# A change to a kernel

A Trainium2 kernel in raw Bass. Each change is traced through the code before it is run; then its result is given, and at the end why.

## The inputs

From the reference program:

~~~python
kernel_name = 'mk_adj_preln_d2_adj_r2_3a23d5'
_drawn_inputs = setup_inputs
def setup_inputs(seed: int=0):
    np.random.seed(seed)
    _w = jnp.asarray
    def _rec_inputs():
        import jax
        import jax.numpy as jnp
        _gk = jax.random.key(seed)
        x = -0.000929 + 1 * jax.random.normal(jax.random.fold_in(_gk, 1), (4096, 128), jnp.float32)
        _a = jax.random.bernoulli(jax.random.fold_in(_gk, 2), 0.00390625, (4096, 4096))
        _a = jnp.logical_or(_a, jnp.eye(4096, dtype=bool))
        _af = _a.astype(jnp.float32)
        adj = _af
        return (x, adj)
    x, adj = _rec_inputs()
    def _L0_gnn_setup():
        import jax, jax.numpy as jnp
        import numpy as np
        N, DIN, DOUT = (4096, 128, 128)
        NEG = -9000000000000000.0
        ALPHA = 0.2
        key = jax.random.key(seed)
        kx, ka, kw, ks, kr = jax.random.split(key, 5)
        X = jax.random.normal(kx, (N, DIN), dtype=jnp.float32)
        A = (jax.random.uniform(ka, (N, N)) < 0.01).astype(jnp.float32)
        A = A.at[jnp.arange(N), jnp.arange(N)].set(1.0)
        lim_w = float(np.sqrt(6.0 / (DIN + DOUT)))
        W = jax.random.uniform(kw, (DOUT, DIN), jnp.float32, -lim_w, lim_w)
        b = jnp.zeros((DOUT,), jnp.float32)
        lim_a = float(np.sqrt(6.0 / (DOUT + 1)))
        a_s = jax.random.uniform(ks, (DOUT, 1), jnp.float32, -lim_a, lim_a)
        a_r = jax.random.uniform(kr, (DOUT, 1), jnp.float32, -lim_a, lim_a)
        return {'X': X, 'A': A, 'W': W, 'b': b, 'a_s': a_s, 'a_r': a_r}
    _L0_gnn_all = _L0_gnn_setup()
    _L0_gnn_in = {k: v for k, v in _L0_gnn_all.items() if k in ('W', 'b', 'a_s', 'a_r')}
    del _L0_gnn_all
    def _L1_gnn_setup():
        import jax, jax.numpy as jnp
        import numpy as np
        N, D = (4096, 128)
        EDGE_PROB = 0.005
        COS_EPS = 1e-08
        key = jax.random.key(seed)
        kx, ka = jax.random.split(key)
        x = jax.random.normal(kx, (N, D), dtype=jnp.float32)
        adj = (jax.random.uniform(ka, (N, N)) < EDGE_PROB).astype(jnp.float32)
        return {'t': jnp.float32(0.0), 'x': x, 'adj': adj, 'alpha': jnp.float32(0.5), 'beta': jnp.float32(1.0)}
    _L1_gnn_all = _L1_gnn_setup()
    _L1_gnn_in = {k: v for k, v in _L1_gnn_all.items() if k in ('t', 'alpha', 'beta')}
    del _L1_gnn_all
    return {'x': x, 'adj': adj, 'L0_gnn_W': _L0_gnn_in['W'], 'L0_gnn_b': _L0_gnn_in['b'], 'L0_gnn_a_s': _L0_gnn_in['a_s'], 'L0_gnn_a_r': _L0_gnn_in['a_r'], 'L1_gnn_t': _L1_gnn_in['t'], 'L1_gnn_alpha': _L1_gnn_in['alpha'], 'L1_gnn_beta': _L1_gnn_in['beta']}
def setup_inputs(seed=0):
    import zlib
    import numpy as np
    out = dict(_drawn_inputs(seed))
    spreads = {'L0_gnn_b': (0.0, 0.1)}
    factors = {}
    for name, (base, spread) in spreads.items():
        noise = np.random.default_rng([zlib.crc32(name.encode()), seed]).standard_normal(out[name].shape)
        drawn = base * np.exp(spread * noise) if base else spread * noise
        out[name] = jnp.asarray(drawn.astype(out[name].dtype))
    for name, factor in factors.items():
        out[name] = (out[name] * factor).astype(out[name].dtype)
    return out
~~~

## The kernel

This version passes the check below. Parts that the changes do not touch are left out, as marked.

~~~python
import math
from collections import namedtuple
from contextlib import ExitStack
from itertools import takewhile
import concourse.bass as bass
from concourse import mybir
ALU = mybir.AluOpType
ACT = mybir.ActivationFunctionType
F32 = mybir.dt.float32
F16 = mybir.dt.float16
BF16 = mybir.dt.bfloat16
U8 = mybir.dt.uint8
# ... lines 13 to 15 left out
P = 128
# ... lines 17 to 19 left out
HN_SCALE = 256.0
# ... lines 21 to 24 left out
Y_SCALE = 8.0
# ... lines 26 to 33 left out
def gat_then_cosine_diffusion(nc, x, adjT, WT, params, out):
    N, D = x.shape
    T = N // P
    CW = 1024
    C = N // CW
    R = CW // P
    HW = CW // 2
    RH = R // 2
    A = D + 1
# ... lines 43 to 47 left out
    assert D == P and N == C * CW
# ... lines 49 to 52 left out
    def wait(engine, semaphore, value):
        if not (isinstance(value, int) and value <= 0):
            engine.wait_ge(semaphore, value)
    with ExitStack() as ctx:
# ... lines 57 to 60 left out
        adj8 = sb("adj8", [P, NT, CW], U8)
        stage_words = sb("stage", [P, 4 * CW + 8])
        stage = stage_words[:, 0:4 * CW].rearrange("p (k i) -> p k i", i=CW)
# ... lines 64 to 66 left out
        wt = sb("wt", [P, 2, CW])
        degs = sb("degs", [P, 2, HW], U16)
        degb = sb("degb", [P, CW], BF16)
        ident = sb("ident", [P, P])
# ... lines 71 to 89 left out
        (C_RMAX, C_RTOP, C_M8R, C_M2R, C_PBS, C_BAS, C_EMA, C_SIG, C_MSIG,
         C_BSC, C_NB, C_E0, C_AS, C_T, C_BND, C_TAU, C_NPBS, C_ISIG) = range(18)
        def col(k):
            return sc[:, k:k + 1]
# ... lines 94 to 104 left out
        h0T = late[:, 0:T * D]
        h0 = late[:, T * D:2 * T * D].rearrange("p (t d) -> p t d", d=D)
# ... lines 107 to 117 left out
        alpha, beta = wk[:, 3 * P + 2:3 * P + 3], wk[:, 3 * P + 3:3 * P + 4]
        brow = wk[:, 3 * P + 4:4 * P + 5]
        wtr = wk[:, 4 * P + 8:4 * P + 8 + HA]
        rs = wk[:, 6 * P:6 * P + 2 * T].rearrange("p (t a) -> p t a", a=2)
        adj_words = flat(adj8[:, :, :]).bitcast(I32).rearrange("p (n i) -> p n i", i=CW // 4)
        degw = flat(degs[:, :, :]).bitcast(I32).rearrange("p (k i) -> p k i", k=2)
        dh = flat(stage[:, :, :]).bitcast(F16).rearrange("p (t k d) -> p t k d", k=2, d=D)
        fin = stage_words[:, 2 * CW:2 * CW + R * A].rearrange("p (r a) -> p r a", a=A)
        Y_BUFFERS = 3
        def ybuf(s):
            w = (0, CW, 2 * CW + R * A)[s % Y_BUFFERS]
            return stage_words[:, w:w + CW].bitcast(F16).rearrange("p (k i) -> p k i", k=2)
        hnT = flat(gbuf[:, :, :])[:, 0:2 * N].rearrange("p (k i) -> p k i", k=2)
        hn = flat(degs[:, :, :]).bitcast(F16).rearrange("p (k t d) -> p k t d", k=2, d=D)
        hsum = ident[:, :]
        tot = degb[:, :].bitcast(F32)[:, 0:A]
        hparts = wt[:, 1, :].bitcast(F16).rearrange("p (k t d) -> p k t d", k=2, d=D)
        ps = ctx.enter_context(nc.psum_tensor("ps", [P, 8, 512], F32))
        def area(k):
            return flat(ps[:, 2 * k:2 * k + 2, :])
        def z_area(z):
            return area((z + 1) % 2)
# ... lines 140 to 144 left out
        cbp = area(3)
        def h_acc(q, r):
            b, o = divmod(r, BK)
            return ps[:, H_BANK[q] + b, o * HA:(o + 1) * HA]
        def h_accs(q, k, n):
            return ps[:, H_BANK[q] + k, 0:n * HA].rearrange("p (r a) -> p r a", a=HA)
        D_BANKS = ((0, 1), (6, 7))
# ... lines 152 to 235 left out
        masks16 = nc.dram_tensor("masks16", [len(S_STEPS) - R, P, CW], F16, kind="Internal").ap()
# ... lines 237 to 245 left out
        c_placed = sem("c_placed")
# ... lines 247 to 251 left out
        wprod_kept = sem("wprod_kept")
# ... lines 253 to 257 left out
        h0_ready = [sem(f"h0_ready{q}") for q in range(C)]
        rs_ready = sem("rs_ready")
        diag_ready = sem("diag_ready")
        bias_kept = sem("bias_kept")
# ... lines 262 to 264 left out
        h0T_ready = sem("h0T_ready")
        H_psum = sem("H_psum")
        H_kept = sem("H_kept")
# ... lines 268 to 278 left out
        scal_ready = sem("scal_ready")
        g_ready = sem("g_ready")
        c_ready = sem("c_ready")
# ... lines 282 to 321 left out
        sums_ready = sem("sums_ready")
        sums_kept = sem("sums_kept")
        out_ready = sem("out_ready")
        stored = sem("stored")
        xt = x.rearrange("(t p) d -> p t d", p=P)
        ot = out.rearrange("(t p) d -> p t d", p=P)
        at = adjT.rearrange("(t p) (c i) -> c t p i", p=P, i=CW)
        POW_LN0 = [q + 1 for q in range(C)]
        def POW_DIS(c):
            return C + 2 * c + 1
        def POW_LN1(c):
            return C + 2 * c + 2
        POW_NORM = (3 * C + 1, 3 * C + 2)
        QUARTER_TURNS = ((0, 0), (1, 0), (0, 1), (1, 1), (0, 2), (0, 3), (1, 2), (1, 3))
# ... lines 336 to 343 stand in the diff
        G_PARTS = [(0, 2), (2, R)] + [(q * R, (q + 1) * R) for q in range(1, C)]
        def wait_loaded(engine, m):
            engine.wait_ge(adj_loaded[m % LOADS], 16 * (m // LOADS + 1))
        block = ctx.enter_context(nc.Block())
        @block.sync
        def _(sp):
            sp.dma_start(par_sb, params).then_inc(w_loaded, 16)
            sp.dma_start(wtr[:, 0:D], WT).then_inc(w_loaded, 16)
            for q in range(C):
                sp.dma_start(res[:, q * R:(q + 1) * R, :], xt[:, q * R:(q + 1) * R, :]).then_inc(x_loaded[q], 16)
            for sub in range(2 * C):
                sp.wait_ge(hn_split, sub + 1)
                for k in range(2):
                    sp.dma_start_transpose(
# ... lines 358 to 360 left out
            for o, st in enumerate(X_STEPS):
                ct, rows = st.t // R, slice(st.c * CW, (st.c + 1) * CW)
# ... lines 363 to 368 left out
                wait(sp, y_whole, X_AFTER[o] + 1)
# ... lines 370 to 379 left out
        def _(pool):
            pool.memset(ident[:, :], 0.0).then_inc(consts_ready, 1)
# ... lines 382 to 387 left out
            pool.affine_select(out=ident[:, :], in_=ident[:, :], compare_op=ALU.not_equal, fill=1.0, base=0,
# ... lines 389 to 408 left out
            def make_G(part, t0, t1):
                product, high = H32[:, t0:t1, 0:D], gbuf[:, t0:t1, 0:D]
                nc.gpsimd.tensor_tensor(product, product, gs[:, t0:t1].unsqueeze(2).broadcast_to([P, t1 - t0, D]),
                                        ALU.mult).then_inc(g_step, 1)
                pool.wait_ge(g_step, 2 * part + 1)
                nc.gpsimd.tensor_copy(high, product).then_inc(g_step, 1)
                pool.wait_ge(g_step, 2 * part + 2)
                nc.gpsimd.tensor_tensor(gbuf[:, t0:t1, A:A + D], product, high, ALU.subtract).then_inc(g_ready, 1)
            def count_edges(c, k):
                m = c * TP + k
                wait_loaded(pool, m)
                if k == 1:
                    wait(pool, degb_ready, c)
                    before = adj_words[:, 2 * m - 2:2 * m, :]
                else:
                    pool.wait_ge(count_step, c * (TP - 1) + k - 1)
# ... lines 425 to 434 stand in the diff
                pool.wait_ge(bias_step, c + 1)
                w = slice(c * R, (c + 1) * R)
                nc.gpsimd.tensor_tensor(res[:, w, :], res[:, w, :], h1[:, w, :], ALU.add).then_inc(att_added, 1)
            for c in range(C):
                for k in range(TP):
                    m = c * TP + k
                    if m + LOADS < NT // 2:
                        if m + LOADS == (NT - T - 25) // 2:
# ... lines 443 to 448 stand in the diff
                            make_G(part, t0, t1)
                    if k >= 1:
# ... lines 451 to 457 stand in the diff
                    if c >= 1 and k == 12:
                        power(POW_LN1(c - 1), rstd, 0, chunk_cols[c - 1])
            def widen_masks(st):
                pool.dma_start(masks16[st.o - R:st.o - R + 4], at[st.c, st.t:st.t + 4]).then_inc(masks_widened, 16)
            AT_ONCE = 5
            for st in S_STEPS[R:R + 4 * AT_ONCE:4]:
                widen_masks(st)
            power(POW_DIS(C - 1), dis, 1, chunk_cols[C - 1])
            power(POW_LN1(C - 1), rstd, 0, chunk_cols[C - 1])
            power(POW_NORM[0], invn, 2, slice(0, T - R))
            power(POW_NORM[1], invn, 2, chunk_cols[C - 1])
            def load_mask(st):
                if st.o >= R + MASKS:
                    pool.wait_ge(y_whole, S_STEPS[st.o - MASKS].s + 1)
# ... lines 472 to 493 left out
        def _(act):
            def normalize(dst, t):
                return nc.scalar.activation(dst, res[:, t, :], ACT.Relu, bias=nmr[:, t:t + 1], scale=rstd[:, t:t + 1])
            act.wait_ge(w_loaded, 16 * 2)
            nc.scalar.activation(abs_w, wtr[:, 0:D], ACT.Abs).then_inc(abs_ready, 1)
            act.wait_ge(wprod_ready, 1)
            nc.scalar.activation(wtr[:, D:A], ps[:, 7, 128:129], ACT.Copy).then_inc(wprod_kept, 1)
            nc.scalar.activation(brow[:, D:A], ps[:, 7, 130:131], ACT.Copy).then_inc(wprod_kept, 1)
            nc.scalar.activation(col(C_BAS), ps[:, 7, 131:132], ACT.Copy).then_inc(wprod_kept, 1)
            nc.scalar.activation(wtr[:, A:HA], ps[:, 7, 0:1], ACT.Copy).then_inc(wprod_kept, 1)
            nc.scalar.activation(col(C_EMA), alpha, ACT.Exp, scale=-1.0).then_inc(scal_ready, 1)
            def norm0(q):
                act.wait_ge(nmr_ready, q + 1)
                for t in range(q * R, (q + 1) * R):
                    ins = nc.scalar.activation(h0[:, t, :], res[:, t, :], ACT.Relu, bias=nmr[:, t:t + 1])
                ins.then_inc(h0_ready[q], 1)
# ... lines 510 to 516 stand in the diff
                    ins = nc.scalar.activation(h0[:, t, :], ident[:, :], ACT.Copy, scale=rs[:, t, 1:2])
                ins.then_inc(diag_ready, 1)
            norm0(0)
            keep_h0T(0)
            norm0(1)
            keep_h0T(2)
            keep_h0T(1)
# ... lines 524 to 530 stand in the diff
                    act.wait_ge(c_ready, 2)
                nc.scalar.activation(c_full(q), area(S_AREA[q]), ACT.Relu, bias=col(C_PBS),
                                     scale=1 - SLOPE).then_inc(c_step, 1)
            def c_exp(q):
                act.wait_ge(c_step, LOW_C[q] - 2)
                nc.scalar.activation(c_full(q), c_full(q), ACT.Exp, scale=-1.0).then_inc(c_step, 1)
                act.wait_ge(c_step, LOW_C[q] - 1)
                nc.scalar.activation(halves(cb[:, q * CW:(q + 1) * CW])[:, 1, :], c_full(q), ACT.Copy,
                                     scale=P_SCALE * BELOW).then_inc(c_step, 1)
            def place_c(q):
                act.wait_ge(c_ready, q + 2)
                wait(act, p_ready, q * T)
                nc.scalar.activation(cbp, cb[:, q * CW:(q + 1) * CW], ACT.Copy).then_inc(c_placed, 1)
            halves_of = [slice(f * HW, (f + 1) * HW) for f in range(2)]
# ... lines 545 to 547 left out
            nc.scalar.activation(c_full(0)[:, h0w], area(0)[:, h0w], ACT.Relu, bias=col(C_PBS),
                                 scale=1 - SLOPE).then_inc(first_c, 1)
            act.wait_ge(shift_ready, 2)
            nc.scalar.activation(vj[:, :], rs[:, :, 0], ACT.Exp, bias=col(C_M8R),
                                 scale=1 - SLOPE).then_inc(vg_ready, 1)
            act.wait_ge(first_c, 1)
            nc.scalar.activation(c_full(0)[:, h0w], c_full(0)[:, h0w], ACT.Exp, scale=-1.0).then_inc(first_c, 1)
            nc.scalar.activation(gj[:, :], rs[:, :, 0], ACT.Exp, bias=col(C_M2R), scale=SLOPE).then_inc(vg_ready, 1)
            act.wait_ge(first_limit, 1)
            nc.scalar.activation(c_full(0)[:, h1w], c_full(0)[:, h1w], ACT.Exp, bias=col(C_NPBS),
                                 scale=-1.0).then_inc(first_c, 1)
            act.wait_ge(first_c, 3)
            nc.scalar.activation(halves(cb[:, halves_of[1]])[:, 1, :], c_full(0)[:, halves_of[1]], ACT.Copy,
                                 scale=P_SCALE * BELOW).then_inc(first_c, 1)
            for f, w in enumerate(halves_of):
# ... lines 563 to 568 stand in the diff
            act.wait_ge(diag_ready, C)
            nc.scalar.activation(ident[:, :], brow[:, 0:D], ACT.Copy).then_inc(bias_kept, 1)
            c_exp(1)
            c_exp(2)
            c_rectify(3, C)
            c_exp(3)
            def norm1(c, rows=range(R)):
                act.wait_ge(nmr_ready, 3 + c)
                for r in rows:
                    ins = normalize(h1[:, c * R + r, :], c * R + r)
                if R - 1 in rows:
                    ins.then_inc(h1_ready, 1)
            def dis_h(q, rows=range(R)):
                act.wait_ge(pow_done, POW_DIS(q))
                for r in rows:
                    t = q * R + r
                    ins = nc.scalar.activation(dh[:, t, 0, :], h1[:, t, :], ACT.Copy, scale=dis[:, t:t + 1])
                if R - 1 in rows:
                    ins.then_inc(dh_hi, 1)
            def squares(q):
# ... lines 589 to 591 left out
                for t in range(R):
                    squared = dh[:, q * R + t, 1, :] if q < C - 1 else area(2)[:, t * D:(t + 1) * D]
# ... lines 594 to 596 left out
            def scale_attention(c):
                act.wait_ge(den_ready, c + 1)
                for r in range(R):
                    ins = nc.scalar.activation(h1[:, c * R + r, :], acc(first_bank(c), r, D), ACT.Copy,
                                               scale=rden[:, r:r + 1])
                ins.then_inc(att_scaled, 1)
            def row_sums(c):
                act.wait_ge(att_added, c + 1)
                for r in range(R):
                    ins = nc.scalar.activation(h1[:, c * R + r, :], res[:, c * R + r, :], ACT.Copy, scale=-1.0 / D,
# ... lines 607 to 609 left out
                for r in range(R):
                    ins = nc.scalar.activation(h1[:, c * R + r, :], res[:, c * R + r, :], ACT.Square,
                                               bias=mv[:, 0, r, 0:1], accum_out=mv[:, 0, r, 1:2])
# ... lines 613 to 625 left out
            def make_hn(c, hf):
                wait(act, hnT_turned, 32 * (2 * c + hf))
                for t in range(RH):
                    tile = c * R + hf * RH + t
                    ins = nc.scalar.activation(hn[:, 0, t, :], row(h1, tile), ACT.Copy, scale=invn[:, tile:tile + 1])
                ins.then_inc(hn_ready, 1)
            def high_hp(c):
                wait(act, hp_ready, c)
                nc.scalar.activation(hparts[:, 0, :, :], h1[:, bass.ds(c * R, R), :], ACT.Copy,
# ... lines 635 to 653 left out
            def expo(z):
# ... lines 655 to 663 left out
                nc.scalar.activation(qbuf(z), z_area(z), ACT.Exp, bias=col(C_NB), scale=col(C_BSC)).then_inc(q_ready, 1)
            def y_high(st):
                act.wait_ge(y_ready, st.o + 1)
                wait(act, y_used, st.s + 1 - Y_BUFFERS)
                nc.scalar.activation(ybuf(st.s)[:, 0, :], qbuf(st.z), ACT.Copy).then_inc(yhi_ready, 1)
            def u_high(st):
# ... lines 670 to 673 left out
                elif st.o >= R:
                    act.wait_ge(y_ready, R)
                nc.scalar.activation(ubuf(st.o)[:, :, 0, :], blocks(qbuf(st.z)), ACT.Identity,
                                     bias=col(C_T)).then_inc(uhi_ready, 1)
            def widen_edges(st):
                if before(XM_BUFFER, st.o) is not None:
                    act.wait_ge(y_whole, X_STEPS[before(XM_BUFFER, st.o)].s + 1)
                elif XM_BUFFER[st.o] >= 2:
                    act.wait_ge(y_whole, S_STEPS[-1].s + 1)
                nc.scalar.activation(xmask(st.o), adj8[:, st.n, :], ACT.Copy).then_inc(xmask_ready, 1)
# ... lines 684 to 694 left out
            if Z_STEPS[-1].kind == "P":
                y_high(Z_STEPS[-1])
        @block.tensor
        def _(pe):
            pe.wait_ge(w_loaded, 16 * 2)
            pe.matmul(ps[:, 7, 0:P], w_sb, as_sb, start=True, stop=True)
            pe.matmul(ps[:, 7, 128:129], w_sb, ar_as[:, 0:1], start=True, stop=True)
            pe.matmul(ps[:, 7, 130:132], bc_sb, ar_as, start=True, stop=True).then_inc(wprod_ready, 1)
            pe.wait_ge(consts_ready, 7)
            pe.wait_ge(abs_ready, 1)
            pe.matmul(ps[:, 6, 0:D], ones[:, :], abs_w, start=True, stop=True).then_inc(l1_psum, 1)
            def keep_clock(n, b):
                for _ in range(n):
                    pe.matmul(ps[:, b, 0:P], ones16[:, :], ones16[:, :], start=True, stop=True)
# ... lines 709 to 728 stand in the diff
                mm.then_inc(H_psum, 1)
            def scores(q, parts=range(CW // 512)):
                pe.wait_ge(diag_ready, DIAGS.index(q) + 1)
                for f in parts:
                    mm = pe.matmul(ps[:, 2 * S_AREA[q] + f, :], ones[:, :],
                                   flat(h0[:, q * R + f * RH:q * R + (f + 1) * RH, :]), start=True, stop=True)
                if CW // 512 - 1 in parts:
                    mm.then_inc(s_psum, 1)
            keep_clock(70, 3)
            turn_h0(0)
            keep_clock(14, 3)
            project(0)
# ... lines 741 to 748 stand in the diff
            pe.wait_ge(rmax_part, 1)
            pe.transpose(ps[0:1, 7, 256:256 + P], col(C_RMAX), ident[:, :]).then_inc(rmax_row, 1)
            scores(0, (1,))
# ... lines 752 to 763 stand in the diff
                    n = c * T + t
                    pe.wait_ge(p_ready, 2 * k0 + n + 1)
                    low, high = (halves(weights(n))[:, k, :] for k in range(HALVES))
                    G = row(gbuf, 2 * k0 + t)
                    for r in range(R):
                        w = slice(r * P, (r + 1) * P)
                        pe.matmul(acc(fb, r, A), high[:, w], G[:, 0:A],
                                  start=t == 0 and isinstance(k0, int) and r % BK == 0, stop=False,
                                  skip_group_check=True)
                        pe.matmul(acc(fb, r, A), high[:, w], G[:, A:2 * A], start=False, stop=False,
                                  skip_group_check=True)
                        mm = pe.matmul(acc(fb, r, A), low[:, w], G[:, 0:A], start=False, stop=False,
                                       skip_group_check=True)
                    mm.then_inc(p_used, 1)
            def attend_three(c, k, k0=0):
                for m in range(k, k + 3):
                    attend(c, m, k0)
            def degrees(c):
                pe.wait_ge(degb_ready, c + 1)
                for r in range(R):
                    mm = pe.matmul(deg_cols(first_bank(c))[:, r:r + 1], degb[:, r * P:(r + 1) * P], onesb[:, 0:1],
                                   start=r == 0, stop=r == R - 1, skip_group_check=True)
                mm.then_inc(deg_psum, 1)
            for c in range(C):
                if c == 0:
                    pe.wait_ge(ones_weighed, 1)
                    pe.wait_ge(g_ready, 1)
                    pe.wait_ge(c_step, 1)
                    attend(0, 0)
# ... lines 793 to 798 stand in the diff
                        if q == C - 1:
                            pe.wait_ge(c_step, 2)
                            scores(q)
                    pe.wait_ge(g_ready, len(G_PARTS))
                    done = 4 + 3 * (C - 2)
                else:
                    if c == 1:
                        pe.wait_ge(c_step, 3 * C - 5)
                    else:
                        pe.wait_ge(att_scaled, c - 1)
                    for k in range(4):
                        attend(c, k)
                        if k == 0:
                            degrees(c - 1)
# ... lines 813 to 819 left out
            def diffuse(c, hf, t):
# ... lines 821 to 823 left out
                for r in range(RH):
                    mm = pe.matmul(ps[:, D_BANKS[hf][r // 2], (r % 2) * 2 * D:(r % 2 + 1) * 2 * D],
                                   edges[:, r * P:(r + 1) * P], dh[:, t, :, :].rearrange("p k d -> p (k d)"),
                                   start=t == 0 and r % 2 == 0, stop=t == T - 1, skip_group_check=True)
                if t == T - 1:
                    mm.then_inc(d_psum[hf], 1)
                elif last(c) and hf == 1 and t in (R - 1, 2 * R - 1):
                    mm.then_inc(dh_passed, 1)
# ... lines 832 to 842 left out
            def cosine(st):
                z = st.z
                wait(pe, q_ready, z - 1)
# ... lines 846 to 849 left out
                for a, b in ((0, 0), (0, 1), (1, 0)):
                    for f in range(CW // 512):
                        mm = pe.matmul(z_area(z)[:, f * 512:(f + 1) * 512], hnT[:, a, st.t * P:(st.t + 1) * P],
                                       hnT[:, b, st.c * CW + f * 512:st.c * CW + (f + 1) * 512],
                                       start=(a, b) == (0, 0), stop=a == 1, skip_group_check=True)
                mm.then_inc(z_ready, 1)
            def weigh(st):
                first, last = st.s % T == 0, st.s % T == T - 1
                pe.wait_ge(y_whole, st.s + 1)
                for r in range(R):
                    if st.s == 0 and r == 2 * BK:
                        pe.wait_ge(d_free[1], C)
                    if first and r % BK == 0:
                        wait(pe, sums_kept, ((st.c - 1) * len(BANKS) + r // BK + 1) if st.c >= 1 else 0)
# ... lines 864 to 867 left out
                    mm = pe.matmul(acc(4, r, A), lo, hp[:, st.t, 0:A], start=False, stop=False, skip_group_check=True)
                    if last and r % BK == BK - 1:
                        mm.then_inc(sums_ready, 1)
                mm.then_inc(y_used, 1)
            def weigh_two(one, two):
                pe.wait_ge(y_whole, two.s + 1)
                for k, n in BANKS:
                    for st in (one, two):
                        for r in range(k * BK, k * BK + n):
# ... lines 877 to 881 left out
                            mm = pe.matmul(acc(4, r, A), lo, hp[:, st.t, 0:A], start=False, stop=False,
                                           skip_group_check=True)
                    if k < len(BANKS) - 1:
                        mm.then_inc(sums_ready, 1)
                mm.then_inc(y_used, 2)
# ... lines 887 to 910 left out
        def _(dve):
            class Chain:
                def __init__(self, semaphore, base=0):
                    self.semaphore, self.base, self.k = semaphore, base, 0
                def link(self, ins):
                    self.k += 1
                    ins.then_inc(self.semaphore, 1)
                    dve.wait_ge(self.semaphore, self.base + self.k)
            pro = Chain(dve_step)
            def row_stats(c, rows):
                for t in rows:
                    ins = nc.vector.bn_stats(bst[:, t, :], res[:, c * R + t, :])
                pro.link(ins)
            def ask_rstd(c, m=0):
                for t in range(R):
                    ins = nc.vector.bn_aggr(mv[:, m, t, :], bst[:, t, :])
                pro.link(ins)
                nc.vector.tensor_scalar(pow_in[:, 0, c * R:(c + 1) * R], mv[:, m, :, 1], LN_EPS, None,
                                        ALU.add).then_inc(pow_asked, 1)
# ... lines 930 to 932 left out
            def ask_rstd_sums(c):
                dve.wait_ge(var_summed, c + 1)
                nc.vector.tensor_scalar(pow_in[:, 0, c * R:(c + 1) * R], mv[:, 0, :, 1], 1.0 / D, LN_EPS,
                                        ALU.mult, ALU.add).then_inc(pow_asked, 1)
# ... lines 937 to 944 left out
            def center(q, m):
                for t in range(R):
                    ins = nc.vector.tensor_scalar(h0[:, q * R + t, :], res[:, q * R + t, :], mv[:, m, t, 0:1], 0.0,
                                                  ALU.subtract, ALU.max)
                ins.then_inc(h0_ready[q], 1)
            def keep_rs(q, k, n):
                t0 = q * R + k * BK
                return nc.vector.tensor_tensor(rs[:, t0:t0 + n, :], h_accs(q, k, n)[:, :, D:HA],
                                               rstd[:, t0:t0 + n].unsqueeze(2).broadcast_to([P, n, 2]), ALU.mult)
            def keep_H(q):
                dve.wait_ge(H_psum, TURNS.index(q) + 1)
                dve.wait_ge(pow_done, POW_LN0[q])
                for k, n in BANKS:
                    ins = keep_rs(q, k, n)
                ins.then_inc(rs_ready, 1)
                for k, n in BANKS:
                    t0 = q * R + k * BK
                    ins = nc.vector.tensor_copy(H32[:, t0:t0 + n, 0:D], h_accs(q, k, n)[:, :, 0:D])
                ins.then_inc(H_kept, 1)
# ... lines 964 to 969 stand in the diff
            dve.wait_ge(x_loaded[0], 16)
            statistics(0, 0)
            negate_mean(0, 0)
            dve.wait_ge(x_loaded[1], 16)
            statistics(1, 1)
            negate_mean(1, 1)
# ... lines 976 to 1002 stand in the diff
                ins = keep_rs(C - 1, k, n)
            ins.then_inc(rs_ready, 1)
            dve.wait_ge(rs_ready, C)
            nc.vector.tensor_reduce(col(C_RMAX), rs[:, :, 0], AX.X, ALU.max).then_inc(rmax_part, 1)
            def keep_last(k, n):
                t0 = (C - 1) * R + k * BK
                return nc.vector.tensor_copy(H32[:, t0:t0 + n, 0:D], h_accs(C - 1, k, n)[:, :, 0:D])
            keep_last(*BANKS[0])
            dve.wait_ge(rmax_row, 1)
            nc.vector.tensor_reduce(sc[0:1, C_RTOP:C_RTOP + 1], ps[0:1, 7, 256:256 + P], AX.X,
                                    ALU.max).then_inc(rmax_one, 1)
            keep_last(*BANKS[1])
            dve.wait_ge(rmax_all, 1)
            nc.vector.scalar_tensor_tensor(out=col(C_PBS), in0=ps[:, 7, 400:401], scalar=1 - SLOPE, in1=col(C_AS),
                                           op0=ALU.mult, op1=ALU.add).then_inc(shift_ready, 1)
            nc.vector.tensor_scalar(col(C_M8R), ps[:, 7, 400:401], -(1 - SLOPE), None, ALU.mult)
            nc.vector.tensor_scalar(col(C_M2R), ps[:, 7, 400:401], -SLOPE, None, ALU.mult).then_inc(shift_ready, 1)
            dve.wait_ge(shift_ready, 1)
            pro.link(nc.vector.tensor_scalar(col(C_NPBS), col(C_PBS), -1.0, None, ALU.mult))
            dve.wait_ge(s_psum, 1)
            nc.vector.tensor_scalar(c_full(0)[:, HW:CW], area(0)[:, HW:CW], 1 - SLOPE, col(C_NPBS),
                                    ALU.mult, ALU.max).then_inc(first_limit, 1)
            keep_last(*BANKS[2]).then_inc(H_kept, 1)
            def weigh_ones():
                pro.link(nc.vector.tensor_scalar(gbuf[:, :, D], gj[:, :], G_SCALE, None, ALU.mult))
                nc.vector.scalar_tensor_tensor(out=gbuf[:, :, A + D], in0=gj[:, :], scalar=G_SCALE, in1=gbuf[:, :, D],
                                               op0=ALU.mult, op1=ALU.subtract).then_inc(ones_weighed, 1)
            def scale_g():
                dve.wait_ge(vg_ready, 2)
                nc.vector.scalar_tensor_tensor(out=gs[:, :], in0=gj[:, :], scalar=col(C_TAU), in1=rstd[:, :],
                                               op0=ALU.mult, op1=ALU.mult).then_inc(g_scaled, 1)
            def pack_v():
                dve.wait_ge(vg_ready, 1)
                pro.link(nc.vector.tensor_scalar(halves(disd[:, :])[:, 1, :], vj[:, :], P_SCALE * BELOW, None, ALU.mult))
                pro.link(nc.vector.scalar_tensor_tensor(out=halves(disd[:, :])[:, 0, :], in0=vj[:, :], scalar=P_SCALE,
                                                        in1=halves(disd[:, :])[:, 1, :], op0=ALU.mult,
                                                        op1=ALU.subtract))
            def first_low_c():
                for f in range(2):
                    w = slice(f * HW, (f + 1) * HW)
                    words = halves(cb[:, w])
                    if f == 0:
                        dve.wait_ge(first_c, 2)
                        pro.link(nc.vector.tensor_scalar(words[:, 1, :], c_full(0)[:, w], P_SCALE * BELOW, None,
# ... lines 1047 to 1050 left out
                    ins = nc.vector.scalar_tensor_tensor(out=words[:, 0, :], in0=c_full(0)[:, w], scalar=P_SCALE,
                                                         in1=words[:, 1, :], op0=ALU.mult, op1=ALU.subtract)
                    ins.then_inc(c_ready, 1)
            def low_c(q):
                dve.wait_ge(c_step, LOW_C[q])
                words = halves(cb[:, q * CW:(q + 1) * CW])
                nc.vector.scalar_tensor_tensor(out=words[:, 0, :], in0=c_full(q), scalar=P_SCALE, in1=words[:, 1, :],
                                               op0=ALU.mult, op1=ALU.subtract).then_inc(c_ready, 1)
            def edge_weights(c, t):
                n = c * T + t
                wait_loaded(dve, n // 2)
                wait(dve, p_used, n + 1 - BUFFERS)
# ... lines 1063 to 1065 left out
            def sum_counts(c):
                dve.wait_ge(count_step, (c + 1) * (TP - 1))
                wait(dve, deg_psum, c)
                even, odd = (degs[:, k, :].bitcast(U8) for k in range(2))
                nc.vector.tensor_tensor(degb[:, :], even, odd, ALU.add).then_inc(degb_ready, 1)
# ... lines 1071 to 1080 left out
            def invert_den(c):
                dve.wait_ge(p_used, (c + 1) * T)
                dve.wait_ge(deg_psum, c + 1)
                for k, n in BANKS:
                    ins = nc.vector.reciprocal(rden[:, k * BK:k * BK + n], accs(first_bank(c), k, n)[:, :, D])
                pro.link(ins)
                ins = nc.vector.tensor_scalar(rden[:, :], rden[:, :], col(C_BND), None, ALU.mult)
                if c < C - 1:
                    ins.then_inc(den_ready, 1)
                else:
                    pro.link(ins)
            def add_attention(c, rows):
                dve.wait_ge(bias_added, 1)
                fb = first_bank(c)
                for r in rows:
                    dst = res[:, c * R + r, :]
                    ins = nc.vector.scalar_tensor_tensor(out=dst, in0=acc(fb, r, D), scalar=rden[:, r:r + 1], in1=dst,
                                                         op0=ALU.mult, op1=ALU.add)
                if R - 1 in rows:
                    ins.then_inc(acc_free, 1)
            def dis_h_low(q, rows=range(R)):
                dve.wait_ge(dh_hi, q + 1)
                for t in rows:
                    t += q * R
                    ins = nc.vector.scalar_tensor_tensor(out=dh[:, t, 1, :], in0=h1[:, t, :], scalar=dis[:, t:t + 1],
                                                         in1=dh[:, t, 0, :], op0=ALU.mult, op1=ALU.subtract)
                if R - 1 in rows:
                    ins.then_inc(dh_lo, 1)
            low, high = range(R // 2), range(R // 2, R)
            pack_v()
            first_low_c()
            weigh_ones()
# ... lines 1113 to 1118 stand in the diff
            low_c(2)
            edge_pairs(0, 13)
            for c in range(1, C):
                sum_counts(c - 1)
                dve.wait_ge(c_placed, c + 2)
                edge_pair(c, 0)
                edge_pair(c, 1)
                edge_pair(c, 2)
                ask_dis(c - 1)
                invert_den(c - 1)
                edge_pairs(c, 3, 7)
                if c == 1:
                    low_c(C - 1)
                edge_pairs(c, 7, 11)
# ... lines 1133 to 1139 left out
            def take_diffusion(chain, c, hf, part):
                dve.wait_ge(d_psum[hf], c + 1)
                for r in range(RH):
                    tile = c * R + hf * RH + r
                    o = (r % 2) * 2 * D + part * D
                    ins = nc.vector.scalar_tensor_tensor(
                        out=row(res, tile), in0=ps[:, D_BANKS[hf][r // 2], o:o + D], scalar=disd[:, bass.ds(tile, 1)],
                        in1=row(res, tile), op0=ALU.mult, op1=ALU.add)
                if part:
                    chain.link(ins)
                else:
                    ins.then_inc(d_free[hf], 1)
            def split_hn(c, hf):
                dve.wait_ge(hn_ready, 2 * c + hf + 1)
                for t in range(RH):
                    tile = c * R + hf * RH + t
                    ins = nc.vector.scalar_tensor_tensor(out=hn[:, 1, t, :], in0=row(h1, tile),
# ... lines 1157 to 1159 left out
            def drop_h1(chain, c):
                w = bass.ds(c * R, R)
                chain.link(nc.vector.scalar_tensor_tensor(out=res[:, w, :], in0=h1[:, w, :], scalar=col(C_MSIG),
                                                          in1=res[:, w, :], op0=ALU.mult, op1=ALU.add))
            def split_h1(chain, c):
                w = bass.ds(c * R, R)
                dve.wait_ge(hp_hi, c + 1)
                chain.link(nc.vector.scalar_tensor_tensor(out=hparts[:, 1, :, :], in0=h1[:, w, :], scalar=H_SCALE,
# ... lines 1168 to 1173 left out
            def beside_diffusion(c):
                take_diffusion(pro, c - 1, 1, 1)
                take_diffusion(pro, c - 1, 1, 0)
                split_hn(c, 0)
                split_hn(c, 1)
                drop_h1(pro, c)
                split_h1(pro, c - 1)
                place_hp(c - 1)
                if last(c):
                    split_h1(pro, c)
                    place_hp(c)
                take_diffusion(pro, c, 0, 1)
                take_diffusion(pro, c, 0, 0)
            def ask_norms(which, w):
                dve.wait_ge(ssq_ready, C - 1 + which)
                nc.vector.tensor_scalar(pow_in[:, 2, w], ssq[:, w], COS_EPS ** 2, 1.0 / HN_SCALE ** 2,
# ... lines 1190 to 1202 left out
            pro.link(nc.vector.tensor_scalar(disd[:, :], dis[:, :], 1.0 / (EDGE_F8 * DH_SCALE ** 2), None, ALU.mult))
            drop_h1(pro, 0)
# ... lines 1205 to 1207 left out
            take_diffusion(pro, 0, 0, 1)
            take_diffusion(pro, 0, 0, 0)
            dve.wait_ge(h1_ready, C)
            nc.vector.tensor_reduce(hsum, h1.rearrange("p t d -> p d t"), AX.X, ALU.add).then_inc(hsum_ready, 1)
# ... lines 1212 to 1214 left out
            dve.wait_ge(scal_ready, 2)
            nc.vector.tensor_scalar(col(C_T), col(C_E0), -1.0, None, ALU.mult).then_inc(ne_ready, 1)
            def take_last(chain):
                dve.wait_ge(d_psum[1], C)
                for k, b in enumerate(D_BANKS[1]):
                    for part in (1, 0):
                        for r in (2 * k, 2 * k + 1):
                            tile = (C - 1) * R + RH + r
                            o = (r % 2) * 2 * D + part * D
                            ins = nc.vector.scalar_tensor_tensor(
                                out=row(res, tile), in0=ps[:, b, o:o + D], scalar=disd[:, tile:tile + 1],
                                in1=row(res, tile), op0=ALU.mult, op1=ALU.add)
                        if part:
                            chain.link(ins)
                        else:
                            ins.then_inc(d_free[1], 1)
            def mask(st):
                dve.wait_ge(q_ready, st.z + 1)
                nc.vector.scalar_tensor_tensor(out=qbuf(st.z), in0=qbuf(st.z), scalar=col(C_E0), in1=adj8[:, st.n, :],
# ... lines 1234 to 1239 left out
            def u_low(st):
                dve.wait_ge(uhi_ready, st.o + 1)
                nc.vector.scalar_tensor_tensor(out=ubuf(st.o)[:, :, 1, :], in0=blocks(qbuf(st.z)), scalar=col(C_E0),
                                               in1=ubuf(st.o)[:, :, 0, :], op0=ALU.subtract,
                                               op1=ALU.subtract).then_inc(ulo_ready, 1)
            def mask_u(st):
                wait(dve, y_used, st.s + 1 - Y_BUFFERS)
# ... lines 1247 to 1251 left out
                nc.vector.tensor_tensor(ybuf(st.s).rearrange("p k (r i) -> p r k i", i=P), ubuf(st.o),
                                        blocks(umask(st.o)).unsqueeze(2).broadcast_to([P, R, 2, P]),
                                        ALU.mult).then_inc(y_whole, 1)
            def mask_x(st):
                wait(dve, y_used, st.s + 1 - Y_BUFFERS)
                dve.wait_ge(x_turned[X_BUFFER[st.o]], 16 * X_USE[st.o])
                dve.wait_ge(xmask_ready, st.o + 1)
                nc.vector.tensor_tensor(ybuf(st.s), xbuf(st.o),
                                        xmask(st.o).unsqueeze(1).broadcast_to([P, 2, CW]), ALU.mult).then_inc(y_whole, 1)
# ... lines 1261 to 1265 left out
            def second_op(st):
                if st.kind == "P":
                    y_low(st)
                elif st.kind == "S":
# ... lines 1270 to 1272 left out
            def finish_bank(c, k, n):
# ... lines 1274 to 1278 left out
                pro.link(nc.vector.tensor_scalar(rden[:, rows], accs(4, k, n)[:, :, D], tot[:, D:A], col(C_ISIG),
                                                 ALU.add, ALU.mult))
                nc.vector.reciprocal(rden[:, rows], rden[:, rows])
                pro.link(nc.vector.tensor_tensor(part, accs(4, k, n)[:, :, 0:D],
                                                 tot[:, 0:D].unsqueeze(1).broadcast_to([P, n, D]), ALU.add))
                finish(c, range(k * BK, k * BK + n))
            def take_sums(c):
                wait(dve, out_ready, c)
                for k, n in BANKS:
# ... lines 1288 to 1291 left out
                    nc.vector.tensor_tensor(fin[:, k * BK:k * BK + n, :], accs(4, k, n),
                                            tot[:, :].unsqueeze(1).broadcast_to([P, n, A]),
                                            ALU.add).then_inc(sums_kept, 1)
            def invert_sums(c):
                dve.wait_ge(sums_kept, (c + 1) * len(BANKS))
                pro.link(nc.vector.reciprocal(rden[:, :], fin[:, :, D]))
                pro.link(nc.vector.tensor_scalar(rden[:, :], rden[:, :], col(C_SIG), None, ALU.mult))
            def finish(c, rows):
                for r in rows:
                    dst = res[:, c * R + r, :]
                    ins = nc.vector.scalar_tensor_tensor(out=dst, in0=fin[:, r, 0:D], scalar=rden[:, r:r + 1],
                                                         in1=dst, op0=ALU.mult, op1=ALU.add)
# ... lines 1304 to 1306 left out
            for st in STEPS:
                if st.s == 2:
                    take_last(pro)
# ... lines 1310 to 1317 left out
                if st.s == 5:
                    dve.wait_ge(tot_psum, 1)
                    nc.vector.tensor_scalar(tot[:, 0:D], ps[:, 7, 0:D], col(C_E0), EDGE * H_SCALE, ALU.mult, ALU.mult)
                    nc.vector.tensor_scalar(tot[:, D:A], col(C_E0), EDGE * H_SCALE * N, None, ALU.mult)
# ... lines 1322 to 1333 left out
def kernel(**inputs):
# ... lines 1335 to 1343 left out
    columns = [W, _np.broadcast_to(a_s, (n, n)), _np.broadcast_to(b[:, None], (n, n)),
               _np.asarray(inputs["L0_gnn_a_r"]), a_s,
               _np.broadcast_to(_np.asarray(inputs["L1_gnn_alpha"]), (n, 1)),
               _np.broadcast_to(_np.asarray(inputs["L1_gnn_beta"]), (n, 1)),
               _np.broadcast_to(b[None, :], (n, n))]
# ... lines 1349 to 1357 left out
~~~

## The check

Each version is built for the chip and then run in the instruction-level simulator with its race detector on. The run must end, and the outputs must be finite and agree with the reference within bounds. A version can fail by a data race, a semaphore race, a deadlock, NaN or inf, wrong values, a read of memory that it has not written, or a refusal by the build. The simulator fills memory that was never written with NaN and refuses most reads of bytes that still belong to an earlier tile.

## Change 1, to the kernel above

~~~diff
--- before.py
+++ after.py
@@ -336,8 +336,9 @@
         FIRST_GROUPS = [(hf, 2 * q + g) for hf, q in QUARTER_TURNS for g in range(2)]
         def last(c):
             return isinstance(c, int) and c == C - 1
-        H_BANK = (4, 0, 4, 4)
+        H_BANK = (5, 5, 2, 2)
         TURNS = (0, 2, 1, 3)
+        T_AREA = (0, 1, 0, 0)
         S_AREA = (0, 2, 1, 2)
         DIAGS = (0, 2, 1, 3)
         LOW_C = (0, 4, 6, 9)
@@ -425,10 +426,14 @@
                     before = degw
                 nc.gpsimd.tensor_tensor(degw, before, adj_words[:, 2 * m:2 * m + 2, :], ALU.add).then_inc(count_step, 1)
             def add_bias(q):
-                pool.wait_ge(bias_kept, 1)
+                if q == 0:
+                    pool.wait_ge(h0_ready[0], 1)
+                else:
+                    pool.wait_ge(bias_kept, 1)
+                bias = brow[:, 0:D] if q == 0 else ident[:, :]
                 w = slice(q * R, (q + 1) * R)
                 ins = nc.gpsimd.tensor_tensor(res[:, w, :], res[:, w, :],
-                                              ident[:, :].unsqueeze(1).broadcast_to([P, R, D]), ALU.add)
+                                              bias.unsqueeze(1).broadcast_to([P, R, D]), ALU.add)
                 ins.then_inc(bias_step if q < C - 1 else bias_added, 1)
             def add_attention(c):
                 pool.wait_ge(att_scaled, c + 1)
@@ -443,6 +448,7 @@
                             pool.wait_ge(s_psum, C)
                         load(m + LOADS)
                     if m == EARLY:
+                        add_bias(0)
                         pool.wait_ge(g_scaled, 1)
                         pool.wait_ge(H_kept, C)
                         for part, (t0, t1) in enumerate(G_PARTS):
@@ -451,7 +457,7 @@
                         count_edges(c, k)
                     if c >= 1 and k == 4:
                         power(POW_DIS(c - 1), dis, 1, chunk_cols[c - 1])
-                    if k == 12:
+                    if c >= 1 and k == 5:
                         add_bias(c)
                     if c >= 1 and k == 6:
                         add_attention(c - 1)
@@ -510,7 +516,7 @@
             def keep_h0T(q):
                 k = TURNS.index(q)
                 act.wait_ge(h0T_psum, k + 1)
-                nc.scalar.activation(h0T[:, q * CW:(q + 1) * CW], area(k % 2), ACT.Copy).then_inc(h0T_ready, 1)
+                nc.scalar.activation(h0T[:, q * CW:(q + 1) * CW], area(T_AREA[k]), ACT.Copy).then_inc(h0T_ready, 1)
             def place_diag(q):
                 act.wait_ge(rs_ready, DIAGS.index(q) + 1)
                 for t in range(q * R, (q + 1) * R):
@@ -524,7 +530,6 @@
             place_diag(0)
             keep_h0T(3)
             place_diag(2)
-            place_diag(1)
             def c_rectify(q, landed):
                 act.wait_ge(s_psum, landed)
                 if q == C - 1:
@@ -563,6 +568,7 @@
                 act.wait_ge(c_ready, f + 1)
                 nc.scalar.activation(cbp[:, w], cb[:, w], ACT.Copy).then_inc(c_placed, 1)
             c_rectify(2, 2)
+            place_diag(1)
             c_rectify(1, 3)
             nc.scalar.activation(col(C_E0), col(C_NB), ACT.Exp).then_inc(scal_ready, 1)
             place_diag(3)
@@ -709,20 +715,16 @@
             def turn_h0(q):
                 pe.wait_ge(h0_ready[q], 1)
                 k = TURNS.index(q)
-                wait(pe, h0T_ready, k - 1)
+                wait(pe, h0T_ready, (0, 0, 1, 3)[k])
                 for t in range(R):
-                    mm = pe.transpose(area(k % 2)[:, t * P:(t + 1) * P], h0[:, q * R + t, :], ident[:, :])
+                    mm = pe.transpose(area(T_AREA[k])[:, t * P:(t + 1) * P], h0[:, q * R + t, :], ident[:, :])
                 mm.then_inc(h0T_psum, 1)
             def project(q):
                 k = TURNS.index(q)
+                pe.wait_ge(h0T_ready, k + 1)
                 if q == 0:
-                    pe.wait_ge(h0T_ready, 1)
                     pe.wait_ge(wprod_kept, 4)
-                if H_BANK[q] == 0:
-                    pe.wait_ge(h0T_ready, C)
-                elif k >= 1:
-                    pe.wait_ge(h0T_ready, k + 1)
-                    pe.wait_ge(H_kept, (k + 1) // 2)
+                wait(pe, H_kept, k - 1)
                 for t in range(R):
                     mm = pe.matmul(h_acc(q, t), h0T[:, (q * R + t) * P:(q * R + t + 1) * P], wtr,
                                    start=True, stop=True)
@@ -741,8 +743,10 @@
             turn_h0(2)
             turn_h0(1)
             project(2)
+            project(1)
             turn_h0(3)
-            project(1)
+            pe.wait_ge(H_kept, 2)
+            keep_clock(14, 4)
             project(3)
             pe.wait_ge(H_kept, 3)
             scores(0, (0,))
@@ -752,12 +756,12 @@
             pe.wait_ge(rmax_one, 1)
             pe.matmul(ps[:, 7, 400:401], ones[0:1, :], sc[0:1, C_RTOP:C_RTOP + 1],
                       start=True, stop=True).then_inc(rmax_all, 1)
+            keep_clock(20, 6)
+            pe.wait_ge(H_kept, C)
             scores(2)
-            pe.wait_ge(H_kept, C)
-            scores(1)
             pe.wait_ge(first_c, 1)
             pe.wait_ge(first_limit, 1)
-            keep_clock(44, 0)
+            keep_clock(40, 0)
             def attend(c, k, k0=0):
                 fb = first_bank(c)
                 for t in (2 * k, 2 * k + 1):
@@ -793,6 +797,8 @@
                     pe.wait_ge(g_ready, 2)
                     for k in range(1, 4):
                         attend(0, k)
+                        if k == 1:
+                            scores(1)
                     for q in range(2, C):
                         pe.wait_ge(g_ready, q + 1)
                         attend_three(0, 4 + 3 * (q - 2))
@@ -964,6 +970,10 @@
             dve.wait_ge(w_loaded, 16 * 2)
             pro.link(nc.vector.scalar_tensor_tensor(out=abs_b, in0=brow[:, 0:D], scalar=-1.0, in1=brow[:, 0:D],
                                                     op0=ALU.mult, op1=ALU.max))
+            nc.vector.tensor_scalar(col(C_BSC), beta, 1.0 / HN_SCALE ** 2, None, ALU.mult)
+            pro.link(nc.vector.scalar_tensor_tensor(out=col(C_NB), in0=beta, scalar=-1.0, in1=beta, op0=ALU.mult,
+                                                    op1=ALU.min))
+            nc.vector.tensor_scalar(col(C_NB), col(C_NB), math.log(Y_SCALE), None, ALU.add)
             dve.wait_ge(l1_psum, 1)
             nc.vector.scalar_tensor_tensor(out=bound, in0=ps[:, 6, 0:D], scalar=H_MAX, in1=abs_b,
                                            op0=ALU.mult, op1=ALU.add)
@@ -976,27 +986,18 @@
             dve.wait_ge(x_loaded[2], 16)
             statistics(2, 0)
             center(2, 0)
+            keep_H(0)
             dve.wait_ge(x_loaded[3], 16)
             statistics(3, 1)
-            dve.wait_ge(wprod_kept, 4)
-            keep_H(0)
             center(3, 1)
+            for q in TURNS[1:C - 1]:
+                keep_H(q)
             pro.link(nc.vector.tensor_reduce(col(C_BND), bound, AX.X, ALU.max))
             pro.link(nc.vector.tensor_scalar(col(C_BND), col(C_BND), TINY, None, ALU.max))
             pro.link(nc.vector.reciprocal(col(C_TAU), col(C_BND)))
             nc.vector.tensor_scalar(col(C_TAU), col(C_TAU), G_SCALE, None, ALU.mult)
-            dve.wait_ge(scal_ready, 1)
-            pro.link(nc.vector.tensor_scalar(col(C_T), col(C_EMA), 1.0, None, ALU.add))
-            nc.vector.tensor_scalar(col(C_ISIG), col(C_EMA), 1.0, None, ALU.add)
-            pro.link(nc.vector.reciprocal(col(C_SIG), col(C_T)))
-            nc.vector.tensor_scalar(col(C_MSIG), col(C_SIG), -1.0, -1.0, ALU.mult, ALU.add)
-            nc.vector.tensor_scalar(col(C_BSC), beta, 1.0 / HN_SCALE ** 2, None, ALU.mult)
-            pro.link(nc.vector.scalar_tensor_tensor(out=col(C_NB), in0=beta, scalar=-1.0, in1=beta, op0=ALU.mult,
-                                                    op1=ALU.min))
-            nc.vector.tensor_scalar(col(C_NB), col(C_NB), math.log(Y_SCALE), None, ALU.add)
+            dve.wait_ge(wprod_kept, 4)
             pro.link(nc.vector.tensor_scalar(col(C_AS), col(C_BAS), brow[:, D:A], 1 - SLOPE, ALU.add, ALU.mult))
-            for q in TURNS[1:C - 1]:
-                keep_H(q)
             dve.wait_ge(H_psum, C)
             dve.wait_ge(pow_done, POW_LN0[-1])
             for k, n in BANKS:
@@ -1113,6 +1114,10 @@
             dve.wait_ge(c_placed, 2)
             for k in range(4):
                 edge_pair(0, k)
+            dve.wait_ge(scal_ready, 1)
+            pro.link(nc.vector.tensor_scalar(col(C_ISIG), col(C_EMA), 1.0, None, ALU.add))
+            pro.link(nc.vector.reciprocal(col(C_SIG), col(C_ISIG)))
+            nc.vector.tensor_scalar(col(C_MSIG), col(C_SIG), -1.0, -1.0, ALU.mult, ALU.add)
             edge_pairs(0, 4, 10)
             low_c(1)
             edge_pairs(0, 10, 13)
~~~

### Trace

1. The diff, hunk by hunk.
 - `H_BANK` becomes (5, 5, 2, 2); `T_AREA = (0, 1, 0, 0)` is new.
 - Pool: `add_bias(0)` waits `h0_ready[0]`, reads `brow`, and moves to `m == EARLY`. The other chunks move from k 12 to k 5.
 - ACT: `keep_h0T` reads `area(T_AREA[k])`. `place_diag(1)` moves behind `c_rectify(2, 2)`.
 - PE: new `h0T_ready` and `H_kept` thresholds. `project(1)` goes before `turn_h0(3)`. `keep_clock(14, 4)` and `keep_clock(20, 6)` are new. `H_kept` C is waited before `scores(2)`. `scores(1)` moves behind `attend(0, 1)`, and 44 clock matmuls become 40.
 - DVE: `C_BSC` and `C_NB` are computed early, the `keep_H` calls move up, the `wprod_kept` wait moves down, and the `C_ISIG`, `C_SIG`, `C_MSIG` work moves after four edge pairs.

2. Banks of H. With HA = 130, three accumulators fit in 512 columns, so 8 tiles take 3 banks. Chunks 0 and 1 take banks 5, 6, 7; chunks 2 and 3 take 2, 3, 4. Does chunk 0 overwrite the weight products in bank 7, columns 0 to 131? ACT copies all four, and `project(0)` keeps `pe.wait_ge(wprod_kept, 4)`. The DVE read of the L1 result in bank 6 comes before `negate_mean(0, 0)`, on which `h0_ready[0]` and then `h0T_ready` 1 depend. Both reuses are ordered.

3. Transposes. The turn order is 0, 2, 1, 3.
 - k=0 uses area 0 (banks 0, 1).
 - k=1 uses area 1 (banks 2, 3) with no wait. Only PE's own clock matmuls touched bank 3 before.
 - k=2 uses area 0 with `h0T_ready` 1, when k=0 has been copied.
 - k=3 uses area 0 with 3, when k=2 has been copied.
 ACT copies in the order 0, 2, 1, 3, so the counts mean what they should.

4. Projections. `wait(pe, H_kept, k - 1)` gives -1, 0, 1, 2.
 - `project(2)` writes banks 2 to 4 after `h0T_ready` 2, so the area 1 copy has ended.
 - `project(1)` at k=2 waits `H_kept` 1: chunk 0 has left banks 5 to 7.
 - `project(3)` waits 2: chunks 0 and 2 have been kept.
 DVE now runs `keep_H(0)`, then 2, then 1, matching TURNS. `keep_H(0)` ahead of `statistics(3, 1)` needs only `project(0)`, which needs chunk 0 alone. No cycle forms.

5. `keep_clock(14, 4)` writes bank 4, columns 0 to 127, where tiles 6 and 7 of chunk 2 lay. The line before it is `pe.wait_ge(H_kept, 2)`, and the next writer is PE's own `project(3)`. It is covered.

6. Bank 7 for the maximum: the transpose writes columns 256 to 383, overlapping tile 7 of chunk 1 at 256 to 259. `pe.wait_ge(H_kept, 3)` precedes it. `scores(2)` writes banks 2 and 3 behind `H_kept` C, so `keep_last` has finished there. `scores(0)` uses banks 0 and 1 after `project(3)` saw `h0T_ready` 4.

7. `keep_clock(20, 6)` comes after the matmul that increments `rmax_all`. Earlier readers of bank 6 (chunk 1 of H) are covered by `H_kept` 3. Who touches bank 6 next? `cbp = area(3)` is banks 6 and 7, and ACT runs `act.wait_ge(c_ready, f + 1)` then `nc.scalar.activation(cbp[:, w], cb[:, w], ACT.Copy)`. At f = 0 the slice is columns 0 to 511, which is all of bank 6.

8. Does that copy wait on anything PE signals after the clock matmuls? Backwards: `c_ready` 1 comes from `first_low_c`, which waits `first_c` 2. `first_c` 2 needs the ReLU of area 0, `shift_ready` and the first `Exp`. `shift_ready` needs `rmax_all` 1, raised before the clock loop. `first_limit` waits `s_psum` 1, raised by `scores(0, (1,))`, also before the loop. `pack_v` needs `vg_ready`, from ACT. The first later PE signal is `s_psum` 2 from `scores(2)`, and the printed ACT code meets it in `c_rectify(2, 2)`, after the `cbp` copies. The ACT lines before the first ReLU and four lines in `first_low_c` are left out; no printed line supplies the edge.

9. Can PE lag in practice? PE has 20 matmuls to issue, while ACT and DVE run several operations before the copy, so the copy normally comes later. That is timing only. Completion of the `rmax_all` matmul says nothing of matmuls issued behind it. The Trainium skill's PSUM page says that a TensorE write and a ScalarE write on one bank and quadrant must be kept apart by semaphore and that the hardware does not arbitrate. Columns 0 to 127 are even the same bytes.

10. The deferred `scores(1)`: it writes area 2, banks 4 and 5, after `diag_ready` 3. ACT reaches `place_diag(1)` once `s_psum` is 2, and both earlier scores have been issued by then. `c_rectify(1, 3)` then raises `c_step` to 2, which `scores(3)` waits for before reusing area 2. LOW_C values 4, 6, 9 still match. `first_bank` and the aliases of the h0 storage are left out, so overlap with them cannot be traced.

11. Bias. `add_bias(0)` writes `res` chunk 0 after `h0_ready[0]`, raised by the last `norm0(0)` read; DVE statistics precede that. `brow[:, 0:D]` was loaded by the parameter DMA. Chunks 1 to 3 use `ident` after `bias_kept`, at k 5 before `add_attention(c - 1)` at k 6; `bias_step` reaches 1, 2, 3 in order.

12. Scalars. `beta` is covered by `w_loaded` 32. `C_NB` is linked before its in-place addition, and later links cover that. `C_AS` still has `wprod_kept` 4 ahead of it. `C_SIG = 1/C_ISIG` equals the old value, and `C_ISIG` is linked before the reciprocal. `scal_ready` 1 is met by `C_EMA`, the first increment. The storage of `bound`, now read later, is left out.

13. Weighing: the bank rotation, thresholds, bias move and scalar move close. What remains is step 7's bank 6, written by the new clock matmuls and by ACT's `cbp` copy with no printed ordering edge. It exists on every schedule as a missing order, though the actual overlap depends on timing. The forecast is a data race on PSUM bank 6.

Verdict before the run: it fails with a data race (chance of passing: 24 in 100).

### Result

The version failed with a data race.

~~~text
PsumBankConflict: PSUM bank conflict (core 0): Activation WRITE(ps) and the earlier PE WRITE(ps) both use PSUM bank 6, partitions 0-31, and nothing orders them: the earlier instruction is PE instruction #190 and engine Activation is only synchronized with PE instructions through #170.
Prior Instruction I-2044 :  PE Matmult out=[dt.float32@ps_set+3072:[[4096, 128], [1, 128]]] in=[dt.float16@ones16_set:[[128, 128], [1, 128]], dt.float16@ones16_set:[[128, 128], [1, 128]]] start_tensor_calc=True stop_tensor_calc=True tile_size=(128, 128) tile_position=(0, 0) 
Current Instruction I-925 : ACT Activation wait:S[c_ready]>=1 out=[dt.float32@ps_set+3072:[[4096, 128], [1, 512]]] in=[dt.float32@cbuf_set+16:[[4128, 128], [1, 512]], 0, 1, 0] func=ActivationFunctionType.Copy  update:S[c_placed]++1
~~~

## Trying a fix

Steps 7 to 9 found it: the earlier PE write, #190, is a matmul of `keep_clock(20, 6)`, and ACT's `cbp` copy behind `c_ready` 1 is synchronized only through #170. A repair needs a bank that no other engine touches before its next PE wait. Bank 5 qualifies: `H_kept` 3 covers chunk 1 there, and its next printed writer is PE's own `scores(1)`.

~~~diff
--- before.py
+++ after.py
@@ -757,5 +757,5 @@
             pe.matmul(ps[:, 7, 400:401], ones[0:1, :], sc[0:1, C_RTOP:C_RTOP + 1],
                       start=True, stop=True).then_inc(rmax_all, 1)
-            keep_clock(20, 6)
+            keep_clock(20, 5)
             pe.wait_ge(H_kept, C)
             scores(2)
~~~

The clock matmuls leave bank 6, so the `cbp` copy meets only PE writes from before `rmax_all`. Bank 5 last held tiles 0 to 2 of chunk 1, which DVE has kept by `H_kept` 3, and `c_rectify(1, 3)` reads area 2 only after `scores(1)` raises `s_psum`. No count changes. The remaining risk is a second fault in left-out aliases, such as `bound`, or in the deferred scores; passing is likelier than not. Chance of passing: 79 in 100.

The patched version passed the check.

The pass confirms that moving the dummies off bank 6 removes the race; the patched version was not run on a chip. The patch cures the fault: it adds no wait, keeps the twenty matmuls and every other edit, and gives up nothing the change set out to do. The same slip shows at no other printed `keep_clock`. The deferred `scores(1)` and the moved bias passed only together with the rest, so neither is proven alone. Another bank is not the only repair: the copy could also wait for a PE signal raised after the dummies. The choice of bank 5 rests partly on left-out lines: with `first_bank` not printed, `attend(0, 0)` may write bank 5 before `scores(1)` does, but that write would be PE's own and in queue order.

## Why change 1 failed

The Trainium skill's PSUM page decides the case: two engines on one bank and quadrant need a semaphore between them. Before the change no printed clock matmul used bank 6. PE's last writes there before the copy were chunk 3 of H from `project(3)`, ahead of `rmax_all`, so ACT's wait on `c_ready` already covered them.

On a chip, overlapping accesses would raise `PSUM_COLLISION` and mostly drop the ACT write, losing factors that the edge weights need; whether they overlap is timing, not run.

The trace in hindsight. The forecast was right. Steps 7 and 8 decided it, and they hold. The doubt in step 8 about left-out ACT and DVE lines is settled: they add no edge that orders the copy after the clock matmuls. The pass of the patched version settles, for the simulator, the left-out aliases in steps 10 and 12, since it keeps every other edit. Step 9's view that the copy normally comes later is a guess about timing, not run on a chip. One detail of step 5 is wrong: columns 0 to 127 of bank 4 lie inside tile 6 of chunk 2 alone, since tile 7 starts at column 130; `H_kept` 2 covers the whole chunk, so its conclusion stands. Step 4 says that `keep_H(0)` needs only `project(0)`, and that this needs chunk 0 alone: `keep_H(0)` also waits for `pow_done` 1, and `project(0)` for `wprod_kept` 4. The pass of the patched version shows that no cycle forms.

To carry over. When dummy clock-keeping matmuls are added or moved to another PSUM bank, check that other engines' earlier accesses to that bank have been waited for. Then find the next access to it by another engine and check that its wait chain reaches a PE signal raised by the last dummy, by a later PE matmul or transpose, or by a PE drain behind them, not one raised just before them.
